# A change to a kernel

A Trainium2 kernel in Tile. Each change is traced through the code before it is run; then its result is given, and at the end why.

## The inputs

From the reference program:

~~~python
kernel_name = 'mk_gnn_resnorm_d1_gnn_r8_220b8f'
_drawn_inputs = setup_inputs
def setup_inputs(seed: int=0):
    np.random.seed(seed)
    _w = jnp.asarray
    def _rec_inputs():
        import jax
        import jax.numpy as jnp
        _gk = jax.random.key(seed)
        x = -0.0005121 + 1.001 * jax.random.normal(jax.random.fold_in(_gk, 1), (6250, 64), jnp.float32)
        _s = jax.random.randint(jax.random.fold_in(_gk, 2), (100000,), 0, 6250, jnp.int32)
        _d = jax.random.randint(jax.random.fold_in(_gk, 3), (100000,), 0, 6250, jnp.int32)
        _loop = jnp.arange(6250, dtype=jnp.int32)
        src = jnp.concatenate([_s, _d, _loop])
        dst = jnp.concatenate([_d, _s, _loop])
        _o = jnp.argsort(dst, stable=True)
        src = src[_o]
        dst = dst[_o]
        edge_attr_64 = -8.16379e-05 + 0.999858 * jax.random.normal(jax.random.fold_in(_gk, 11), (206250, 64), jnp.float32)
        return (x, src, dst, edge_attr_64)
    x, src, dst, edge_attr_64 = _rec_inputs()
    def _L0_gnn_setup():
        import jax, jax.numpy as jnp
        import numpy as np
        N = 6250
        EG = 200000
        IN = 64
        OUT = 64
        H = 4
        D = OUT // H
        key = jax.random.key(seed)
        ks = jax.random.split(key, 12)
        s = 1.0 / np.sqrt(IN)
        return {'x': jax.random.normal(ks[0], (N, IN), jnp.float32), 'edge_attr': jax.random.normal(ks[1], (EG, IN), jnp.float32), 'edge_index': jax.random.randint(ks[2], (2, EG), 0, N, jnp.int32), 'Wq': jax.random.uniform(ks[3], (OUT, IN), jnp.float32, -s, s), 'bq': jax.random.uniform(ks[4], (OUT,), jnp.float32, -s, s), 'Wk': jax.random.uniform(ks[5], (OUT, IN), jnp.float32, -s, s), 'bk': jax.random.uniform(ks[6], (OUT,), jnp.float32, -s, s), 'We': jax.random.uniform(ks[7], (OUT, IN), jnp.float32, -s, s), 'be': jax.random.uniform(ks[8], (OUT,), jnp.float32, -s, s), 'Wv': jax.random.uniform(ks[9], (OUT, IN), jnp.float32, -s, s), 'bv': jax.random.uniform(ks[10], (OUT,), jnp.float32, -s, s)}
    _L0_gnn_all = _L0_gnn_setup()
    _L0_gnn_in = {k: v for k, v in _L0_gnn_all.items() if k in ('Wq', 'bq', 'Wk', 'bk', 'We', 'be', 'Wv', 'bv')}
    del _L0_gnn_all
    return {'x': x, 'src': src, 'dst': dst, 'edge_attr_64': edge_attr_64, 'L0_gnn_Wq': _L0_gnn_in['Wq'], 'L0_gnn_bq': _L0_gnn_in['bq'], 'L0_gnn_Wk': _L0_gnn_in['Wk'], 'L0_gnn_bk': _L0_gnn_in['bk'], 'L0_gnn_We': _L0_gnn_in['We'], 'L0_gnn_be': _L0_gnn_in['be'], 'L0_gnn_Wv': _L0_gnn_in['Wv'], 'L0_gnn_bv': _L0_gnn_in['bv']}
def setup_inputs(seed=0):
    import zlib
    import numpy as np
    out = dict(_drawn_inputs(seed))
    spreads = {}
    factors = {'L0_gnn_bq': 2.919}
    for name, (base, spread) in spreads.items():
        noise = np.random.default_rng([zlib.crc32(name.encode()), seed]).standard_normal(out[name].shape)
        drawn = base * np.exp(spread * noise) if base else spread * noise
        out[name] = jnp.asarray(drawn.astype(out[name].dtype))
    for name, factor in factors.items():
        out[name] = (out[name] * factor).astype(out[name].dtype)
    return out
~~~

## The kernel

This version passes the check below. Parts that the changes do not touch are left out, as marked.

~~~python
from contextlib import ExitStack
import concourse.bass as bass
import concourse.tile as tile
from concourse import mybir
from concourse._compat import with_exitstack
F32 = mybir.dt.float32
BF16 = mybir.dt.bfloat16
I32 = mybir.dt.int32
AF = mybir.ActivationFunctionType
OP = mybir.AluOpType
AX = mybir.AxisListType
P = 128
N = 6250
C = 64
H = 4
D = C // H
E = 206250
T = -(-E // P)
G = 8
NG = -(-T // G)
STEPS = [(g, 2) for g in range(0, NG - 8, 2)] + [(g, 1) for g in range(NG - 8, NG)]
NS = len(STEPS)
NR2 = 112
ONES = NS - 8
WHOLE = NS - 2
LG = 2
RG = 16
NB = 50
NR = P * NB
RING = 8
STEP = 31
SLACK = 27
BATCHES = 16, 32, 42, 47
STORES = 16, 32, 42, 47, 48, 49
KEYS = 26 * 8
KEYBUFS = 2
W = 42
CB = 10
KVB = 5
TB = 4
PAD = N
SPARE = N + 1
TABLES = 4
BIG = N // P
REST = N - BIG * P
def tiles_of(g):
    return min(G, T - g * G)
def tiles_in(s):
    return sum(tiles_of(g) for g in groups_of(s))
def groups_of(s):
    return range(STEPS[s][0], STEPS[s][0] + STEPS[s][1])
BATCH = 4
UNITS = NB // 2
MOST = 5
LEAD = 6
XG = 5
def first_unit(g):
    return UNITS * ((g - LEAD) // 3) + (0, 9, 17)[(g - LEAD) % 3]
def when(k):
    return max(g for g in range(LEAD + 3 * k // UNITS + 3) if first_unit(g) <= k)
LAST = max(m for m in range(1, NG) if when(UNITS * m - 1) + 8 < NG)
BEGIN = [when(UNITS * m) for m in range(LAST)]
READY = [when(UNITS * m + UNITS - 1) for m in range(LAST)]
PICKED = [(READY[m] + 4, READY[m] + 5) for m in range(LAST)]
ALL_PICKED = {g for pair in PICKED for g in pair}
assert len(ALL_PICKED) == 2 * LAST and min(ALL_PICKED) > XG
assert all(BEGIN[m + 1] > BEGIN[m] + 1 for m in range(LAST - 1))
def place_of(g):
    s = max(s for s in range(NS) if STEPS[s][0] <= g)
    return s, (g - STEPS[s][0]) * G
def is_picked(g, j):
    return g in ALL_PICKED and j >= tiles_of(g) - 2
BLOCKS = (RING, 24, 4), (24, 40, READY[0] + 4), (40, BIG + 1, READY[0] + 6)
def about_where(g):
    return STEP * g + g // 32
def layer_norm(nc, pool, acc, p, b):
    mean = pool.tile([P, b], F32, name="mean")[:p]
    nc.vector.tensor_reduce(mean, acc, axis=AX.X, op=OP.add)
    nc.vector.tensor_scalar(mean, mean, 1.0 / C, None, op0=OP.mult)
    nc.vector.tensor_sub(acc, acc, mean[:, :, None].to_broadcast([p, b, C]))
    sq = pool.tile([P, b, C], F32, name="sq")[:p]
    nc.scalar.activation(sq, acc, AF.Square)
    var = pool.tile([P, b], F32, name="var")[:p]
    nc.vector.tensor_reduce(var, sq, axis=AX.X, op=OP.add)
    nc.vector.tensor_scalar(var, var, 1.0 / C, 1e-5, op0=OP.mult, op1=OP.add)
    nc.scalar.activation(var, var, AF.Sqrt)
    nc.vector.reciprocal(var, var)
    nc.vector.tensor_mul(acc, acc, var[:, :, None].to_broadcast([p, b, C]))
@with_exitstack
def tile_gnn(ctx: ExitStack, tc: tile.TileContext, x, x_blocks, by_rows, xT, wT, bias, beT, weT, eT, src, src_rows, dst,
             dst_rows, out):
    nc = tc.nc
    consts = ctx.enter_context(tc.tile_pool(name="consts", bufs=1))
    dram = ctx.enter_context(tc.tile_pool(name="dram", bufs=1, space=bass.MemoryType.DRAM))
    ctx.enter_context(tc.manual_schedule())
    x_blocks = x_blocks.rearrange("p (b c) -> p b c", c=C)
    out = out.rearrange("p (b c) -> p b c", c=C)
    kv_tab = dram.tile([NR, 2 * C], F32, name="kv_tab")
    q3_tab = dram.tile([NR, 3 * C], BF16, name="q3_tab")
    key_tab = dram.tile([NR2, 2 * G * P], BF16, name="key_tab")
    kv_v = kv_tab.rearrange("(p b) c -> p b c", p=P)
    q3_v = q3_tab.rearrange("(p b) (i c) -> p b i c", p=P, i=3)
    src_i = consts.tile([P, T], I32, name="src_i")
    dst_i = consts.tile([P, T], I32, name="dst_i")
    kvs = [consts.tile([P, 2 * G, 2 * C], F32, name=f"kv{i}") for i in range(KVB)]
    def kv_of(g):
        s = max(s for s in range(NS) if STEPS[s][0] <= g)
        j = (g - STEPS[s][0]) * G
        return kvs[s % KVB][:, j:j + G, :]
    diff = consts.tile([P, P], I32, name="diff")
    nc.gpsimd.iota(diff, pattern=[[1, P]], base=0, channel_multiplier=-1)
    row_i = consts.tile([P, 1], I32, name="row_i")
    nc.gpsimd.iota(row_i, pattern=[[0, 1]], base=0, channel_multiplier=1)
    ident = consts.tile([P, P], F32, name="ident")
    ident_b = consts.tile([P, P], BF16, name="ident_b")
    row = consts.tile([P, 1], F32, name="row")
    row3 = consts.tile([P, 1], F32, name="row3")
    from_row = consts.tile([P, 1], F32, name="from_row")
    upper = consts.tile([P, 1], F32, name="upper")
    half_b = consts.tile([P, 1], BF16, name="half_b")
    row_b = consts.tile([P, 1], BF16, name="row_b")
    minus_row3 = consts.tile([P, 1], F32, name="minus_row3")
    one_p = consts.tile([P, 1], F32, name="one_p")
    ones_b = consts.tile([3, P], BF16, name="ones_b")
    key = consts.tile([P, T, 2], BF16, name="key")
    key_i = consts.tile([P, KEYS], I32, name="key_i")
    base = consts.tile([2, NR2], I32, name="base")
    above = consts.tile([P, 7, 32], F32, name="above")
    below = consts.tile([P, 7, 32], F32, name="below")
    n_wide = consts.tile([1, 1], I32, name="n_wide")
    we_sb = consts.tile([P, 2 * C], F32, name="we_sb")
    be_p = consts.tile([3, G, C], BF16, name="be_p")
    wkv = consts.tile([P, 2, 2 * C], F32, name="wkv")
    w2 = consts.tile([P, 2 * C], F32, name="w2")
    bkv_p = consts.tile([3, BATCH, 2 * C], BF16, name="bkv_p")
    parts = consts.tile([P, NB // 2, 3, 2, C], BF16, name="parts")
    be_col = consts.tile([P, 1], F32, name="be_col")
    acc = consts.tile([P, RING, C], F32, name="acc")
    loads = ctx.enter_context(tc.tile_pool(name="loads", bufs=4))
    windows = ctx.enter_context(tc.tile_pool(name="windows", bufs=8))
    B = BIG + 1
    y = consts.tile([P, B, C], F32, name="y")
    y_flat = y.rearrange("p b c -> p (b c)")
    early = y_flat.bitcast(BF16)
    early_to = [early[:3 * W, k * G * P:(k + 1) * G * P].rearrange("p (j e) -> p j e", j=G) for k in range(4)]
    early_from = early[:, 4 * G * P:4 * G * P + BATCH * P]
    early_odd = y_flat[:, 2 * G * P + BATCH * P // 2:][:, :BATCH * P].bitcast(I32)
    ET, QW, at = {}, {}, {}
    SRC, FROM, ODD, KB, TO = ({} for _ in range(5))
    def fetch_edges(q):
        lo, hi = q * LG * G // 2, min((q + 1) * LG * G, T) // 2
        et = loads.tile([P, LG * G // 2, P], F32, name="et")
        nc.sync.dma_start(et[:, :hi - lo, :], eT[:, lo:hi, :])
        for g in range(q * LG, min((q + 1) * LG, NG)):
            ET[g] = et[:, (g % LG) * G // 2:(g % LG + 1) * G // 2, :]
    def fetch_queries(g):
        if g % RG == 0:
            for i in range(2):
                _, vs = nc.values_load_multi_w_load_instructions(
                    base[i:i + 1, g // 2:(g + RG) // 2], engines=[mybir.EngineType.SP], min_val=0,
                    max_val=N, skip_runtime_bounds_check_because="the least of some destinations")
                for k, v in enumerate(vs):
                    at[g + 2 * k + i] = v
        QW[g] = windows.tile([3 * W, C], BF16, name="qw")
        nc.sync.dma_start(QW[g], q3_tab[bass.ds(at[g], W), :].rearrange("n (i c) -> (n i) c", i=3))
    def fetch_sources(m, pool):
        if m < LAST:
            SRC[m] = pool.tile([P, BATCH * P], I32, name="srcs")
            nc.sync.dma_start(SRC[m], src_rows[m:m + 1, :].to_broadcast([P, BATCH * P]))
    def sources(m, from_, odd):
        if m < LAST:
            FROM[m], ODD[m] = from_, odd
            nc.scalar.activation(FROM[m], SRC[m], AF.Identity, bias=from_row, scale=0.5)
            nc.vector.tensor_scalar(ODD[m], SRC.pop(m), 1, None, op0=OP.bitwise_and)
    def fetch_keys(g, pool):
        kb = pool.tile([3 * W, 2 * G * P], BF16, name="kb", bufs=KEYBUFS)
        for i in range(2):
            KB[g + i] = kb[:, i * G * P:(i + 1) * G * P]
        return nc.sync.dma_start(kb, key_tab[g // 2:g // 2 + 1, :].to_broadcast([3 * W, 2 * G * P]))
    def onehot_rows(g, to):
        n = tiles_of(g)
        TO[g] = to
        nc.scalar.activation(TO[g][:, :n, :],
                             KB.pop(g)[:, :n * P].rearrange("p (j e) -> p j e", j=n),
                             AF.Square, bias=minus_row3[:3 * W])
    def onehot_rows_rest(g):
        n = tiles_of(g)
        nc.scalar.activation(TO[g][:, :n, :], TO[g][:, :n, :], AF.Relu, bias=one_p[:3 * W],
                             scale=-1.0)
    def keys(t0):
        n = min(KEYS, T - t0)
        nc.vector.tensor_scalar(key_i[:, :n], dst_i[:, t0:t0 + n], P - 1, None, op0=OP.bitwise_and)
        nc.vector.tensor_copy(key[:, t0:t0 + n], key_i[:, :n, None].to_broadcast([P, n, 2]))
    def gather_kv(g, j):
        t = g * G + j
        return nc.gpsimd.indirect_dma_start(
            out=kv_of(g)[:, j, :], out_offset=None, in_=kv_tab[:, :],
            in_offset=bass.IndirectOffsetOnAxis(ap=src_i[:, t:t + 1], axis=0))
    def lots(s):
        some = []
        for g in groups_of(s):
            js = [j for j in range(tiles_of(g)) if not is_picked(g, j)]
            some += [(g, js[:len(js) // 2]), (g, js[len(js) // 2:])]
        return some
    def alone(some):
        return [(g, [j]) for g, js in some for j in js]
    def behind(ins, other):
        tc.add_manual_dep(ins.ins, other.ins.name, mybir.DependencyInfo(
            mybir.DependencyClass.Sync, mybir.DependencyReason.DATA), reason="lots")
    def gather(lot):
        (g, js), after = lot
        for j in js:
            ins = gather_kv(g, j)
            if j == js[0]:
                behind(ins, after)
    with tc.tile_pool(name="nodes", bufs=1) as nodes, \
            tc.tile_pool(name="chunks", bufs=2) as chunks, \
            tc.tile_pool(name="npsum", bufs=4, space=bass.MemoryType.PSUM) as npsum:
        about_i = nodes.tile([NG // 2, 2], I32, name="about_i")
        nc.gpsimd.iota(about_i, pattern=[[STEP, 2]], base=0, channel_multiplier=2 * STEP)
        from_i = nodes.tile([P, 7, 32], I32, name="from_i")
        nc.gpsimd.iota(from_i, pattern=[[32 * STEP + 1, 7], [STEP, 32]], base=P - SLACK,
                       channel_multiplier=0)
        over_i = nodes.tile([P, 6], I32, name="over_i")
        nc.gpsimd.iota(over_i, pattern=[[-16, 6]], base=-16, channel_multiplier=1)
        three_i = nodes.tile([P, W], I32, name="three_i")
        nc.gpsimd.iota(three_i, pattern=[[-3, W]], base=-3, channel_multiplier=1)
        slots = [kv.rearrange("p t c -> p (t c)") for kv in kvs]
        x_nodes = slots[1][:, :30 * C], slots[3][:, :20 * C]
        src_x = nodes.tile([P, XG * G], I32, name="src_x")
        nc.scalar.dma_start(src_x, src[:, :XG * G])
        w_sb = nodes.tile([C + 1, 3 * C], F32, name="w_sb")
# ... lines 233 to 235 left out
        tab = tables.enter_context(tc.tile_pool(name="tables", bufs=1))
        xT_sb = tab.tile([C + 1, NR], F32, name="xT_sb")
        ones = tab.tile([NB - CB, P], F32, name="ones")
        ones_tab = dram.tile([NB - CB, P], F32, name="ones_tab")
        rows_i = tab.tile([NR2, 2, G * P], I32, name="rows_i")
        key_rows = tab.tile([NR2, 2, G * P], BF16, name="key_rows")
# ... lines 242 to 254 left out
        bkv_all = nodes.tile([P, 2 * C], F32, name="bkv_all")
        nc.sync.dma_start(bkv_all, bias[:, :2 * C].to_broadcast([P, 2 * C]))
        bkv_sb = nodes.tile([3, 2 * C], F32, name="bkv_sb")
        nc.sync.dma_start(bkv_sb, bias[:, :2 * C].to_broadcast([3, 2 * C]))
        be_sb = nodes.tile([3, C], F32, name="be_sb")
# ... lines 260 to 265 left out
        XS = [x_rows[:, g * G:(g + 1) * G, :] for g in range(XG - 1)]
        XS.append(nodes.tile([P, G, C], F32, name="xs"))
        first_tiles = [(g, j) for g in range(XG) for j in range(G)]
        mark = []
        def collect(g, j):
            ins = nc.gpsimd.indirect_dma_start(
                out=XS[g][:, j, :], out_offset=None, in_=x[:, :],
                in_offset=bass.IndirectOffsetOnAxis(ap=src_x[:, g * G + j:g * G + j + 1], axis=0))
            if mark:
                behind(ins, mark[-1])
        for _ in range(G):
            collect(*first_tiles.pop(0))
        about = nodes.tile([NG // 2, 2], F32, name="about")
        over = nodes.tile([P, 6], F32, name="over")
        more32 = nodes.tile([P, 1], F32, name="more32")
        three = nodes.tile([P, W], F32, name="three")
        def numbers():
            nc.vector.tensor_scalar(ident, diff, 0.0, None, op0=OP.is_equal)
            nc.vector.tensor_copy(ident_b, ident)
            nc.vector.tensor_copy(row, row_i)
        def expected():
            nc.vector.tensor_copy(about, about_i)
            nc.vector.tensor_scalar(over, over_i, -0.5, None, op0=OP.is_gt)
            nc.vector.tensor_reduce(more32, over, axis=AX.X, op=OP.add)
            nc.vector.tensor_scalar(about, about, more32[:NG // 2], None, op0=OP.add)
        def thirds_of():
            nc.vector.tensor_scalar(three, three_i, -0.5, None, op0=OP.is_gt)
            nc.vector.tensor_reduce(row3, three, axis=AX.X, op=OP.add)
            nc.vector.tensor_scalar(row3, row3, 3.0, None, op0=OP.mult)
            nc.vector.tensor_scalar(minus_row3, row3, -1.0, None, op0=OP.mult)
        def constants():
            nc.vector.tensor_scalar(from_row, row, -float(NB // 2), P + 0.75, op0=OP.mult, op1=OP.add)
            nc.vector.tensor_scalar(upper, row, C - 0.5, None, op0=OP.is_gt)
            nc.vector.tensor_copy(row_b, row_i)
            nc.vector.tensor_scalar(row_i, row_i, 1, None, op0=OP.arith_shift_right)
            nc.vector.tensor_scalar(half_b, row_i, P + 1.0, None, op0=OP.add)
            nc.vector.memset(one_p, 1.0)
            nc.vector.memset(ones_b, 1.0)
        def three_parts(out_, values, n, times):
            part = nodes.tile([3, n], BF16, name="part", bufs=2)
            mask = nodes.tile([3, 1], F32, name="mask", bufs=2)
            cut = nodes.tile([3, n], F32, name="cut", bufs=2)
            nc.vector.memset(cut, 0.0)
            for i in range(3):
                nc.vector.tensor_copy(part, values)
                nc.vector.tensor_scalar(mask, row[:3], float(i), None, op0=OP.is_equal)
                nc.vector.scalar_tensor_tensor(cut, part, mask, cut, op0=OP.mult, op1=OP.add)
                if i < 2:
                    nc.vector.tensor_sub(values, values, part)
            nc.vector.tensor_copy(out_, cut[:, None, :].to_broadcast([3, times, n]))
        def weights():
            nc.vector.tensor_scalar(wkv[:, :, :C], wkv[:, :, :C], 1.0 / D ** 0.5, None, op0=OP.mult)
            nc.vector.tensor_scalar(bkv_all[:, :C], bkv_all[:, :C], 1.0 / D ** 0.5, None, op0=OP.mult)
            nc.vector.tensor_add(w2, wkv[:, 0], wkv[:, 1])
            nc.vector.tensor_scalar(bkv_sb[:, :C], bkv_sb[:, :C], 1.0 / D ** 0.5, None, op0=OP.mult)
        most = nodes.tile([NR2, 2], F32, name="most")
        least = nodes.tile([NR2, 2], F32, name="least")
        def destinations():
            turned = npsum.tile([2, NR2], F32, name="ps")
# ... lines 325 to 328 left out
            off = nodes.tile([NG // 2, 2], F32, name="off")
            nc.vector.tensor_sub(about, least[:NG // 2], about)
            nc.vector.tensor_scalar(off, about, SLACK + 0.5, None, op0=OP.is_gt)
            nc.vector.tensor_add(most[:NG // 2], most[:NG // 2], off)
            nc.vector.tensor_scalar(off, about, -SLACK - 0.5, None, op0=OP.is_lt)
            nc.vector.tensor_add(most[:NG // 2], most[:NG // 2], off)
            wide = nodes.tile([NR2, 1], F32, name="wide")
            nc.vector.tensor_reduce(wide, most, axis=AX.X, op=OP.add)
            one = nodes.tile([NR2, 1], F32, name="one")
            nc.vector.memset(one, 1.0)
            for i in range(2):
                nc.vector.tensor_scalar(key_rows[:, i], rows_i[:, i], least[:, i:i + 1], 3.0,
                                        op0=OP.subtract, op1=OP.mult)
            return wide, one
        def masks():
            nc.vector.tensor_scalar(from_i, from_i, P - 1, None, op0=OP.bitwise_and)
            from_f = nodes.tile([P, 7, 32], F32, name="from_f")
            nc.vector.tensor_copy(from_f, from_i)
            nc.vector.tensor_scalar(above, from_f, row, None, op0=OP.is_le)
            nc.vector.tensor_scalar(below, from_f, row, None, op0=OP.is_gt)
        q3 = nodes.tile([P, NB, 3, C], BF16, name="q3")
        late = []
        def rest_of_q():
            q, two = late.pop(0)
            nc.scalar.activation(q3[:, two, 1], q, AF.Copy)
            nc.vector.tensor_sub(q3[:, two, 2], q, q3[:, two, 1])
        for i in range(NB // CB):
            bs = slice(i * CB, (i + 1) * CB)
            kv_sb = chunks.tile([P, CB, 2 * C], F32, name="kv_sb")
            for b in range(0, CB, 2):
                two = slice(i * CB + b, i * CB + b + 2)
                ps = npsum.tile([P, 2, 3 * C], F32, name="ps")
                for u in range(2):
                    c0 = (i * CB + b + u) * P
                    mark.append(nc.tensor.matmul(ps[:, u, :], xT_sb[:, c0:c0 + P], w_sb, start=True,
                                                 stop=True))
                nc.scalar.activation(kv_sb[:, b:b + 2, :], ps[:, :, :2 * C], AF.Copy)
                q = ps[:, :, 2 * C:]
                nc.scalar.activation(q3[:, two, 0], q, AF.Copy)
                nc.vector.tensor_sub(q, q, q3[:, two, 0])
                late.append((q, two))
                if len(late) > 1:
                    rest_of_q()
# ... lines 372 to 382 left out
                if place == (2, 4):
                    nc.vector.tensor_reduce(most, rows_i, axis=AX.X, op=OP.max)
                if place == (2, 8):
                    nc.vector.tensor_reduce(least, rows_i, axis=AX.X, op=OP.min)
# ... lines 387 to 413 left out
        pw = npsum.tile([1, 1], F32, name="ps")
# ... lines 415 to 418 left out
        late_pool = later.enter_context(tc.tile_pool(name="later", bufs=1))
# ... lines 420 to 428 left out
        def x_turned(g, h):
            tp = npsum.tile([P, 2, P], F32, name="tp", bufs=2)
            for u in range(2):
                j = 4 * h + 2 * u
                nc.tensor.transpose(tp[:, u, :], XS[g][:, j:j + 2, :].rearrange("p j c -> p (j c)"),
                                    ident)
            xe = nodes.tile([P, 2, P], F32, name="xe", bufs=2)
            nc.scalar.activation(xe, tp, AF.Copy)
            return xe
        def first_kv(g, h, xe):
            pv = npsum.tile([P, 4, 2 * C], F32, name="pv", bufs=2)
            for u in range(2):
                nc.tensor.matmul(pv[:, 2 * u:2 * u + 2, :], xe[:, u, :], wkv, start=True, stop=True)
            return nc.vector.tensor_add(kv_of(g)[:, 4 * h:4 * h + 4, :], pv,
                                        bkv_all[:, None, :].to_broadcast([P, 4, 2 * C]))
        def parts_of_x(i, part):
            us = slice(i * 5, (i + 1) * 5)
            xu = x_nodes[i // 3].rearrange("p (u t c) -> p u t c", t=2, c=C)[:, i % 3 * 5:][:, :5]
            if part == 2:
                nc.vector.tensor_sub(parts[:, us, 2], xu, parts[:, us, 1])
            else:
                nc.scalar.activation(parts[:, us, part], xu, AF.Copy)
                if part == 0:
                    nc.vector.tensor_sub(xu, xu, parts[:, us, 0])
# ... lines 453 to 481 left out
    def edge_values(pe, et, n):
        nc.tensor.matmul(pe[:, :n, :], ones_b, be_p[:, :n, :], start=True, stop=False,
                         skip_group_check=True)
        for u in range(n // 2):
            nc.tensor.matmul(pe[:, 2 * u:2 * u + 2, :], et[:, u, :], we_sb, start=False,
                             stop=u == n // 2 - 1, skip_group_check=True)
    rv = nc.values_load(n_wide[0:1, 0:1], min_val=0, max_val=NR2 * 4)
    with tc.If(rv == 0) as branch:
        with tc.tile_pool(name="work", bufs=2) as work, \
                tc.tile_pool(name="accp", bufs=1) as accp, \
                tc.tile_pool(name="fixed", bufs=1, space=bass.MemoryType.PSUM) as fixed, \
                tc.tile_pool(name="psum", bufs=1, space=bass.MemoryType.PSUM) as psum:
            OH, OF, EB, TERM, MSG, SCORE, HOT = ({} for _ in range(7))
            still = fixed.tile([P, 4 * P], F32, name="still")
# ... lines 496 to 500 left out
            room = fixed.tile([P, 4 * P], F32, name="room")
            pa = room[:, :3 * C]
            sum_ = room[:, 3 * C:4 * C]
            px = [fixed.tile([P, 4 * P], F32, name=f"pick{k}") for k in range(2)]
            xs = [accp.tile([P, 4 * P], F32, name=f"x{k}") for k in range(2)]
            ee = fixed.tile([P, G // 2, P], F32, name="ee")
            qq = fixed.tile([P, G // 2, P], F32, name="qq")
            qe = [fixed.tile([P, G, C], F32, name=f"qe{k}") for k in range(2)]
            def rooms_of(m):
                return px[m % 2].rearrange("p (j c) -> p j c", j=BATCH)
            def pairs(ap):
                return ap.rearrange("p (a b) -> p a b", b=2)
            def from_odd():
                return (work.tile([P, BATCH * P], BF16, name="from"),
                        work.tile([P, BATCH * P], I32, name="odd", bufs=3))
            def pieces(g):
                some, k, end = [], max(first_unit(g), 0), min(first_unit(g + 1), UNITS * LAST)
                while k < end:
                    some.append((k, min(end, k + MOST, (k // UNITS + 1) * UNITS)))
                    k = some[-1][1]
                return some
            def hots(k, end):
                m, lo, hi = k // UNITS, k % UNITS, (end - 1) % UNITS + 1
                HOT[k] = work.tile([P, MOST, BATCH * P], BF16, name="hot", bufs=5)
                shape = [P, hi - lo, BATCH * P // 2, 2]
                nc.vector.tensor_tensor(
                    HOT[k][:, :hi - lo].rearrange("p b (a c) -> p b a c", c=2),
                    pairs(FROM[m])[:, None].to_broadcast(shape),
                    block2[:, lo:hi, None, :].to_broadcast(shape), op=OP.is_equal)
            def by_two(todo):
                blocks = [(k, w, w + 1 == end) for k, end in todo for w in range(k, end)]
                return [blocks[i:i + 2] for i in range(0, len(blocks), 2)]
            def picks(todo):
                for k, w, last in todo:
                    hot = HOT.pop(k) if last else HOT[k]
                    m, u = w // UNITS, w % UNITS
                    for part in range(3):
                        product(px[m % 2], parts[:, u, part].rearrange("p t c -> p (t c)"),
                                         hot[:, w - k, :], start=u == 0 and part == 0,
                                         stop=u == UNITS - 1 and part == 2)
            def picked(m):
                nc.vector.scalar_tensor_tensor(xs[m % 2], ODD.pop(m), upper, px[m % 2], op0=OP.is_equal,
                                               op1=OP.mult)
            def picked_kv(m):
                rooms = rooms_of(m)
                product(rooms, ones_b, bkv_p, start=True, stop=False, skip_group_check=True)
                for j in range(BATCH):
                    product(rooms[:, j], xs[m % 2][:, j * P:(j + 1) * P], w2,
                                     start=False, stop=j == BATCH - 1, skip_group_check=True)
            def place_kv(m):
                for i, g in enumerate(PICKED[m]):
                    n = tiles_of(g)
                    nc.scalar.activation(kv_of(g)[:, n - 2:n, :], rooms_of(m)[:, 2 * i:2 * i + 2], AF.Copy)
            mark = []
            def product(*aps, **kw):
                mark.append(nc.tensor.matmul(*aps, **kw))
            def edges(g):
                n = tiles_of(g) // 2
                product(ee[:, :n, :], we_sb, ET[g][:, :n, :], start=True, stop=True)
            def biased(g):
                n = tiles_of(g) // 2
                EB[g] = work.tile([P, G // 2, P], F32, name="eb")
                nc.scalar.activation(EB[g][:, :n], ee[:, :n], AF.Identity, bias=be_col)
            def queries(g):
                n = tiles_of(g)
                for u in range(2):
                    product(qq[u * C:(u + 1) * C, :n // 2, :], QW[g], TO[g][:, u:n:2, :],
                                     start=True, stop=True)
            def terms(g):
                n = tiles_of(g) // 2
                TERM[g] = work.tile([P, G // 2, P], F32, name="term")
                nc.vector.tensor_mul(TERM[g][:, :n], EB.pop(g)[:, :n], qq[:, :n])
            def turn(g):
                for u in range(tiles_of(g) // 2):
                    nc.tensor.transpose(qe[g % 2][:, 2 * u:2 * u + 2, :].rearrange("p j c -> p (j c)"),
                                        TERM[g][:, u, :], ident)
            def onehot_edges(s):
                n, t0 = tiles_in(s), STEPS[s][0] * G
                if s <= ONES or (s - ONES) % 2 == 0:
                    OH[s] = work.tile([P, 2 * G, P], BF16, name="of")
                else:
                    OH[s] = OH[s - 1][:, G:]
                shape = [P, n, P // 2, 2]
                nc.vector.tensor_tensor(OH[s].rearrange("p t (a c) -> p t a c", c=2)[:, :n],
                                        pairs(col)[:, None].to_broadcast(shape),
                                        key[:, t0:t0 + n, None, :].to_broadcast(shape),
                                        op=OP.is_equal)
            def products(g):
                n = tiles_of(g)
                prod = work.tile([P, G, C], F32, name="prod", bufs=1)
                nc.vector.tensor_mul(prod[:, :n, :], kv_of(g)[:, :n, :C], qe[g % 2][:, :n, :])
                SCORE[g] = work.tile([P, G, H], F32, name="score", bufs=3)
                score = SCORE[g][:, :n]
                nc.vector.tensor_reduce(score, prod[:, :n, :].rearrange("p g (h d) -> p g h d", h=H),
                                        axis=AX.X, op=OP.add)
                nc.vector.tensor_scalar(score, score, -5.0, 5.0, op0=OP.max, op1=OP.min)
            def weigh(g):
                score = SCORE[g][:, :tiles_of(g)]
                nc.scalar.activation(score, score, AF.Exp)
            def message(g):
                s, k = place_of(g)
                n = tiles_of(g)
                if s < WHOLE:
                    if k == 0:
                        MSG[s] = work.tile([P, 2 * G, 3, C], BF16, name="msg")
                    to = qe[g % 2][:, :n, :]
                else:
                    MSG[s] = kvs[(s - 2) % KVB][:, G:, :C]
                    to = MSG[s][:, :n, :]
                nc.vector.tensor_mul(to.rearrange("p g (h d) -> p g h d", h=H),
                                     kv_of(g)[:, :n, C:].rearrange("p g (h d) -> p g h d", h=H),
                                     SCORE[g][:, :n, :, None].to_broadcast([P, n, H, D]))
            def part_of(g, i):
                s, k = place_of(g)
                n = tiles_of(g)
                return qe[g % 2][:, :n, :], MSG[s][:, k:k + n, i, :]
            def keep(g, i):
                left, part = part_of(g, i)
                nc.scalar.activation(part, left, AF.Copy)
            def take(g, i):
                left, part = part_of(g, i)
                nc.vector.tensor_sub(left if i == 0 else part_of(g, 2)[1], left, part)
            def widen(s):
                n = tiles_in(s)
                OF[s] = kvs[s % KVB][:, G:, :]
                nc.scalar.activation(OF[s][:, :n, :], OH[s][:, :n, :], AF.Copy)
            def pa_of(s):
                return {NS - 3: px[0][:, :3 * C], NS - 2: px[1][:, :C], NS - 1: ee[:, 0, :C]}.get(s, pa)
            def sums(s):
                n = tiles_in(s)
                for j in range(n):
                    product(pa_of(s), (OF if s >= WHOLE else OH)[s][:, j, :],
                            MSG[s][:, j].rearrange("p i c -> p (i c)") if s < WHOLE else MSG[s][:, j, :],
                            start=j == 0, stop=j == n - 1,
                                     skip_group_check=True)
            def slot_of(b):
                return acc[:, b, :] if b < RING else y[:, b, :]
            def mask_of(mask, s):
                g = STEPS[s][0]
                return mask[:, g // 32, g % 32:g % 32 + 1]
            def first_row(s):
                return about_where(STEPS[s][0]) - SLACK
            def add(s):
                b = first_row(s) // P
                what = pa_of(s)
                if s < WHOLE:
                    nc.vector.tensor_reduce(sum_, what.rearrange("p (i c) -> p c i", i=3), axis=AX.X,
                                            op=OP.add)
                    what = sum_
                for k, mask in ((b, above), (b + 1, below)):
                    if 0 <= k < BIG + 1:
                        slot = slot_of(k)
                        nc.vector.scalar_tensor_tensor(slot, what, mask_of(mask, s), slot,
                                                       op0=OP.mult, op1=OP.add)
            stats = accp.tile([P, B, 2], F32, name="stats")
            rstd = accp.tile([P, B], F32, name="rstd")
            due = {b: min([s for s in range(NS) if first_row(s) >= (b + 1) * P] + [NS])
                   for b in range(B)}
            assert due[B - 3] <= NS - 4 and due[B - 2] < NS and first_row(NS - 1) // P == B - 1
            assert BATCHES[-1] == B - 2
            def fetch_blocks(g):
                for lo, hi, when_ in BLOCKS:
                    if g == when_:
                        nc.sync.dma_start(y[:, lo:hi, :], x_blocks[:, lo:hi, :])
            def spreads(b):
                six = work.tile([P, 6], F32, name="six")
                nc.vector.bn_stats(six, slot_of(b))
                nc.vector.bn_aggr(stats[:, b, :], six)
            def roots(lo, hi):
                nc.vector.tensor_scalar(rstd[:, lo:hi], stats[:, lo:hi, 1], 1e-5, None, op0=OP.add)
                nc.scalar.activation(rstd[:, lo:hi], rstd[:, lo:hi], AF.Sqrt)
            def scales(lo, hi):
                nc.vector.reciprocal(rstd[:, lo:hi], rstd[:, lo:hi])
            def norm(b):
                nc.vector.tensor_scalar(y[:, b, :], slot_of(b), stats[:, b, 0:1], rstd[:, b:b + 1],
                                        op0=OP.subtract, op1=OP.mult)
                if b + 1 in STORES:
                    lo = max([0] + [k for k in STORES if k <= b])
                    nc.sync.dma_start(out[:, lo:b + 1, :], y[:, lo:b + 1, :])
            def last_add(s):
                nc.vector.scalar_tensor_tensor(y[:, B - 1, :], pa_of(s), mask_of(above, s), y[:, B - 1, :],
                                               op0=OP.mult, op1=OP.add)
            closed, scaled, normed = 0, 0, 0
            step_of = {g: s for s in range(NS) for g in groups_of(s)}
            ends = {groups_of(s)[-1]: s for s in range(NS)}
            fetch_sources(1, work)
            fetch_keys(4, work)
            fetch_edges(2)
            for g in range(2):
                edges(g)
                biased(g)
                queries(g)
                terms(g)
            turn(0)
            edges(2)
            biased(2)
            for mc in pieces(0):
                hots(*mc)
            for g in range(NG + 1):
                now, before = g < NG, g > 0
                todo, ahead = pieces(g), pieces(g + 1)
                going, where = [], []
                if g < 2:
                    going = alone(lots(4)[2 * g:2 * g + 2])
                elif now and step_of[g] + KVB - 1 < NS:
                    going = lots(step_of[g] + KVB - 1)
                    going = alone(going[:2] if g == groups_of(step_of[g])[0] else going[2:])
                if g % LG == 0 and g + 3 * LG < NG:
                    fetch_edges(g // LG + 3)
                if g + 1 in BEGIN[1:]:
                    fetch_sources(BEGIN.index(g + 1) + 1, work)
                if g + 4 < NG:
                    fetch_queries(g + 4)
                if g % 2 == 0 and g + 6 < NG:
                    fetch_keys(g + 6, work)
                done = [s for s in range(NS) if groups_of(s)[-1] + 2 == g]
                parted = now and step_of[g] < WHOLE
                fetch_blocks(g)
                if now:
                    products(g)
                    weigh(g)
                for mc in ahead[:1]:
                    hots(*mc)
                if now:
                    message(g)
                if g + 4 < NG:
                    onehot_rows(g + 4, work.tile([3 * W, G, P], BF16, name="to", bufs=4))
                if parted:
                    keep(g, 0)
                for mc in ahead[1:]:
                    hots(*mc)
                if parted:
                    take(g, 0)
                if g > groups_of(ONES - 1)[-1]:
                    for s in done:
                        add(s)
                if g - 1 in READY:
                    picked(READY.index(g - 1))
                where.append(mark[-1])
                if g + 3 < NG:
                    edges(g + 3)
                if g - 2 in READY:
                    picked_kv(READY.index(g - 2))
                    place_kv(READY.index(g - 2))
                where.append(mark[-1])
                for some in by_two(todo):
                    picks(some)
                    where.append(mark[-1])
                if g + 1 < NG:
                    turn(g + 1)
                if g + 2 < NG:
                    queries(g + 2)
                where.append(mark[-1])
                if g - 1 in ends and now:
                    sums(ends[g - 1])
                if g + 4 < NG:
                    onehot_rows_rest(g + 4)
                if parted:
                    keep(g, 1)
                if g + 3 < NG:
                    biased(g + 3)
                if g in BEGIN:
                    sources(BEGIN.index(g) + 1, *from_odd())
                for i, lot in enumerate(going):
                    gather((lot, where[i * len(where) // len(going)]))
                for h in ([g] if g < NG - 3 else []) + ([g + 1] if NG - 4 <= g < NG - 1 else []):
                    if h not in ends:
                        continue
                    s = ends[h]
                    t0 = STEPS[s][0] * G
                    for t in range(t0, t0 + tiles_in(s)):
                        if t and t % KEYS == 0:
                            keys(t)
                    onehot_edges(s)
                    if s >= WHOLE:
                        widen(s)
                if parted:
                    take(g, 1)
                if g <= groups_of(ONES - 1)[-1]:
                    for s in done:
                        add(s)
                if g + 2 < NG:
                    terms(g + 2)
                if done:
                    while closed < B - 2 and due[closed] <= done[-1] + 1:
                        spreads(closed)
                        closed += 1
                    if closed in BATCHES and closed > scaled:
                        roots(scaled, closed)
                        scales(scaled, closed)
                        scaled = closed
                    for _ in range(3):
                        if normed < scaled:
                            norm(normed)
                            normed += 1
            sums(NS - 1)
            spreads(B - 2)
            assert normed == B - 2
            roots(B - 2, B - 1)
            last_add(NS - 1)
            spreads(B - 1)
            roots(B - 1, B)
            scales(B - 2, B - 1)
            norm(B - 2)
            scales(B - 1, B)
            norm(B - 1)
    with branch.Else():
        sums = [dram.tile([NR, C], F32, name=f"sums{i}") for i in range(TABLES)]
        with tc.tile_pool(name="gconsts", bufs=1) as gc, \
                tc.tile_pool(name="gloads", bufs=3) as loads, \
                tc.tile_pool(name="ggath", bufs=3) as gath, \
                tc.tile_pool(name="gwork", bufs=1) as work, \
                tc.tile_pool(name="gpsum", bufs=2, space=bass.MemoryType.PSUM) as psum:
            zeros = gc.tile([P, CB * C], F32, name="zeros")
            nc.vector.memset(zeros, 0.0)
            for s in sums:
                for i in range(0, NB, CB):
                    nc.scalar.dma_start(s.rearrange("(p n) c -> p (n c)", p=P)[:, i * C:(i + CB) * C],
                                        zeros)
            q_tab = dram.tile([NR, C], F32, name="q_tab")
            q_sb = gc.tile([P, NB, C], F32, name="q_sb")
            parts = gc.tile([P, NB, 3, C], BF16, name="parts")
            nc.sync.dma_start(parts, q3_v)
            nc.vector.tensor_add(q_sb, parts[:, :, 1], parts[:, :, 2])
            nc.vector.tensor_add(q_sb, q_sb, parts[:, :, 0])
            nc.sync.dma_start(q_tab.rearrange("(p b) c -> p b c", p=P), q_sb)
            upto = gc.tile([P, P], F32, name="upto")
            nc.vector.tensor_scalar(upto, diff, 0.0, None, op0=OP.is_le)
            spare = gc.tile([P, 1], F32, name="spare")
            nc.vector.tensor_scalar(spare, row, float(SPARE), None, op0=OP.add)
            dst_f = gc.tile([P, T], F32, name="dst_f")
            nc.vector.tensor_copy(dst_f, dst_i)
            dst_s = gc.tile([P, T], F32, name="dst_s")
            nc.vector.tensor_scalar(dst_s, dst_f, spare, None, op0=OP.subtract)
            ET, Q, AGG, IDX = {}, {}, {}, {}
            def load(g):
                n = tiles_of(g) // 2
                ET[g] = loads.tile([P, G // 2, P], F32, name="get")
                nc.sync.dma_start(ET[g][:, :n, :], eT[:, g * G // 2:g * G // 2 + n, :])
            def gather(g, j):
                if j == 0:
                    Q[g] = gath.tile([P, G, C], F32, name="gq")
                t = g * G + j
                if g >= 2 * 4 or is_picked(g, j):
                    gather_kv(g, j)
                nc.gpsimd.indirect_dma_start(
                    out=Q[g][:, j, :], out_offset=None, in_=q_tab[:, :],
                    in_offset=bass.IndirectOffsetOnAxis(ap=dst_i[:, t:t + 1], axis=0))
            def scatter(g, j):
                nc.gpsimd.indirect_dma_start(
                    out=sums[(g * G + j) % TABLES][:, :],
                    out_offset=bass.IndirectOffsetOnAxis(ap=IDX[g][:, j:j + 1], axis=0),
                    in_=AGG[g][:, j, :], in_offset=None, compute_op=OP.add)
            def compute(g):
                n = tiles_of(g)
                t0 = g * G
                same = work.tile([P, G, P], F32, name="same")
                count = work.tile([P, G], F32, name="count")
                for b in range(n // 4):
                    pb = psum.tile([P, 4, P], F32, name="gpb")
                    for i in range(4):
                        t = t0 + 4 * b + i
                        nc.tensor.transpose(pb[:, i, :], dst_f[:, t:t + 1].to_broadcast([P, P]), ident)
                    for i in range(4):
                        j = 4 * b + i
                        nc.vector.scalar_tensor_tensor(
                            same[:, j, :], pb[:, i, :], dst_f[:, t0 + j:t0 + j + 1], upto,
                            op0=OP.is_equal, op1=OP.mult, accum_out=count[:, j:j + 1])
                rows = work.tile([P, G], F32, name="rows")
                nc.vector.scalar_tensor_tensor(rows[:, :n], count[:, :n], 1.0, dst_s[:, t0:t0 + n],
                                               op0=OP.is_equal, op1=OP.mult)
                IDX[g] = work.tile([P, G], I32, name="idx", bufs=3)
                nc.vector.tensor_scalar(IDX[g][:, :n], rows[:, :n], spare, None, op0=OP.add)
                pe = psum.tile([P, G, C], F32, name="gpe")
                edge_values(pe, ET[g], n)
                prod = work.tile([P, G, C], F32, name="gprod")
                nc.vector.tensor_mul(prod[:, :n, :], kv_of(g)[:, :n, :C], Q[g][:, :n, :])
                nc.vector.tensor_mul(prod[:, :n, :], prod[:, :n, :], pe[:, :n, :])
                score = work.tile([P, G, H], F32, name="gscore")
                nc.vector.tensor_reduce(score[:, :n, :],
                                        prod[:, :n, :].rearrange("p g (h d) -> p g h d", h=H),
                                        axis=AX.X, op=OP.add)
                nc.vector.tensor_scalar(score[:, :n, :], score[:, :n, :], -5.0, 5.0,
                                        op0=OP.max, op1=OP.min)
                nc.scalar.activation(score[:, :n, :], score[:, :n, :], AF.Exp)
                AGG[g] = work.tile([P, G, C], F32, name="agg", bufs=2)
                msg = work.tile([P, G, C], F32, name="gmsg")
# ... lines 888 to 890 left out
                pa = psum.tile([P, G, C], F32, name="gpa")
# ... lines 892 to 894 left out
            for g in range(2):
                load(g)
                for j in range(tiles_of(g)):
                    gather(g, j)
            for g in range(NG + 1):
                if g + 2 < NG:
                    load(g + 2)
                if g < NG:
                    compute(g)
                for j in range(G):
                    if g + 2 < NG and j < tiles_of(g + 2):
                        gather(g + 2, j)
                    if g and j < tiles_of(g - 1):
                        scatter(g - 1, j)
        with tc.tile_pool(name="last", bufs=1) as last:
            B = BIG + 1
            acc = last.tile([P, B, C], F32, name="gacc")
            nc.sync.dma_start(acc, x_blocks)
            for i, s in enumerate(sums):
                part = last.tile([P, B, C], F32, name="part", bufs=2)
# ... lines 915 to 919 left out
def kernel(x, src, dst, edge_attr_64, L0_gnn_Wq, L0_gnn_bq, L0_gnn_Wk, L0_gnn_bk,
# ... lines 921 to 924 left out
    def padded(a, n, value=0):
        a = np.asarray(a)
        return np.concatenate([a, np.full((n - a.shape[0], *a.shape[1:]), value, a.dtype)])
    def whole(a):
        return np.ascontiguousarray(np.asarray(a))
    x = whole(x)
    edges = padded(edge_attr_64, P * T).reshape(T // 2, 2, P, C)
    arrays = {
        "in_x": x,
# ... lines 934 to 940 left out
        "in_weT": whole(np.asarray(L0_gnn_We).T),
        "in_eT": whole(edges.transpose(1, 3, 0, 2)).reshape(P, T // 2, P),
        "in_src": whole(padded(src, P * T).reshape(T, P).T),
        "in_src_rows": padded(src, P * T).reshape(T, P)[
# ... lines 945 to 950 left out
    args = [nc.dram_tensor(n, a.shape, mybir.dt.from_np(a.dtype), kind="ExternalInput").ap()
            for n, a in arrays.items()]
    args.append(nc.dram_tensor("out", (P, (BIG + 1) * C), F32, kind="ExternalOutput").ap())
    with tile.TileContext(nc) as tc:
        tile_gnn(tc, *args)
    result = np.asarray(run_bass_kernel_spmd(nc, [arrays], core_ids=[0]).results[0]["out"])
    return whole(result.reshape(P, BIG + 1, C).transpose(1, 0, 2).reshape(P * (BIG + 1), C)[:N])
~~~

## The check

Each version is built for the chip and then run in the instruction-level simulator with its race detector on. The run must end, and the outputs must be finite and agree with the reference within bounds. A version can fail by a data race, a semaphore race, a deadlock, NaN or inf, wrong values, a read of memory that it has not written, or a refusal by the build. The simulator fills memory that was never written with NaN and refuses most reads of bytes that still belong to an earlier tile. Tile gives a tile its slot at its first write; tiles of one tag take their slots in the order in which the code first writes them, while other ready work may be reordered; a deadlock over slots is found when the kernel is built.

## Change 1, to the kernel above

~~~diff
--- before.py
+++ after.py
@@ -55,9 +55,9 @@
 LEAD = 6
 XG = 5
 def first_unit(g):
-    return UNITS * ((g - LEAD) // 3) + (0, 9, 17)[(g - LEAD) % 3]
+    return 7 * (g - LEAD)
 def when(k):
-    return max(g for g in range(LEAD + 3 * k // UNITS + 3) if first_unit(g) <= k)
+    return LEAD + k // 7
 LAST = max(m for m in range(1, NG) if when(UNITS * m - 1) + 8 < NG)
 BEGIN = [when(UNITS * m) for m in range(LAST)]
 READY = [when(UNITS * m + UNITS - 1) for m in range(LAST)]
@@ -716,9 +716,14 @@
                 done = [s for s in range(NS) if groups_of(s)[-1] + 2 == g]
                 parted = now and step_of[g] < WHOLE
                 fetch_blocks(g)
+                where.append(mark[-1])
+                if g + 3 < NG:
+                    edges(g + 3)
                 if now:
                     products(g)
                     weigh(g)
+                if g + 3 < NG:
+                    biased(g + 3)
                 for mc in ahead[:1]:
                     hots(*mc)
                 if now:
@@ -736,9 +741,6 @@
                         add(s)
                 if g - 1 in READY:
                     picked(READY.index(g - 1))
-                where.append(mark[-1])
-                if g + 3 < NG:
-                    edges(g + 3)
                 if g - 2 in READY:
                     picked_kv(READY.index(g - 2))
                     place_kv(READY.index(g - 2))
@@ -757,8 +759,6 @@
                     onehot_rows_rest(g + 4)
                 if parted:
                     keep(g, 1)
-                if g + 3 < NG:
-                    biased(g + 3)
                 if g in BEGIN:
                     sources(BEGIN.index(g) + 1, *from_odd())
                 for i, lot in enumerate(going):
~~~

### Trace

1. Hunks in diff order.
 - `first_unit(g)` becomes `7 * (g - LEAD)` and `when(k)` becomes `LEAD + k // 7`. These feed LAST, BEGIN, READY, PICKED, BLOCKS, `pieces`, and so tags `hot`, `from`, `odd`, `srcs` and banks `px`.
 - `where.append`, `edges(g + 3)` (PE into `ee`) move before `products(g)`.
 - `biased(g + 3)` (ScalarE, `ee` to tag `eb`) moves after `weigh(g)`.
 - The old places of both are removed.

2. Constants. T=1612, NG=202, UNITS=25. LAST needs 6+(25m-1)//7+8 < 202: m=52 gives 6+185+8=199, m=53 gives 203, so LAST=52. BEGIN = 6, 9, 13, 16, 20, 23, ...; READY = 9, 13, 16, 20, 23, 27, ..., 191. `first_unit(when(k))` = 7*(k//7) <= k, so the pair agrees. Gaps of both lists are 3 or 4, so PICKED holds 104 distinct groups, from 13 to 196; each assert holds.

3. New shape: READY[0] = BEGIN[1] = 9, so one group can span two batches. Units of g=9 are 21..27, split `(21,25),(25,28)`. Of g=13, 49..55: `(49,50),(50,55),(55,56)`, three pieces. Do five `hot` slots suffice, since `hots` of `ahead` precede `picks(todo)`? With the boundary at offset 1 or 6 there are three pieces, otherwise two. Boundaries lie 25 units apart, so adjacent groups of 7 cannot both hold one. At most 3+2=5 are live, and a sixth follows picks of an earlier trip. The last group, 191, has units 1295..1299, one piece. Slots suffice exactly.

4. Is FROM written before a spanning group's hots? Hots for batch 1 are issued at g=8; `sources(1)` runs at g=6. For batch 2, at g=12; `sources(2)` at g=9. Generally BEGIN[m] <= BEGIN[m+1]-3. Tag `from` has two slots: at g=9 FROM[2] is made, FROM[1] is live, and FROM[0] had its last hots at g=8. A later trip, BEGIN[5]=23, makes FROM[6] while FROM[4] ended its hots at g=22. This closes. `srcs` is fetched one trip ahead, consumed next trip.

5. ODD lives longer: `picked(m)` runs at READY[m]+1, which can be BEGIN[m+1]+1. At g=13 ODD[3] is written while ODD[1] (read at g=14) and ODD[2] are live: three, and the tag has `bufs=3`. ODD[0] is in `early_odd`, read at g=10. At g=16, ODD[4] takes ODD[1]'s slot, already read at 14. No slot wait points forward.

6. `px` banks: in g=9 batch 0 stops in px[0], batch 1 starts in px[1], separate PSUM tiles. Batch 2 reuses px[0] at g=13; `picked(0)` is at 10, `picked_kv(0)` and `place_kv(0)` at 11. In general the reuse comes at BEGIN[m+2] >= READY[m]+3. The Trainium skill says a start flag clears only its own bank's bits, so px[1]'s open sum is untouched by px[0]'s group.

7. `place_kv` at READY+2 fills groups READY+4 and READY+5, two trips before use. `PICKED` drives both gather (through `is_picked`) and place, so tiles not picked are gathered. Last place is at 193, before px is borrowed for sums of steps 102 and 103 (groups 199, 200).

8. BLOCKS move to trips 13 and 15. `early_from` covers blocks 32..35 and is last read at g=8; `early_odd` covers 36..43, last read at 10. Adds need block 24 only from about g=96, so the later load still precedes them.

9. Does the earlier `edges(g + 3)` find its operand? At g=0, ET[3] comes from the q=1 fetch in lines not printed, and the old order used it in the same trip. At even g the fetch covers g+6 and g+7. `ee` was last read by `biased(g + 2)` one trip before. At the last, g=198 makes edges(201); `sums(104)` uses `ee` after that read.

10. `eb` has two slots: biased(g+3) now comes earlier but still after terms(g+1) at the end of trip g-1. Live are g+2 and g+3. At g=0, EB[3] takes EB[1]'s slot, freed by terms(1) before the loop. Scalar waits only for edges, which on PE follows only the prior trip's work, so no cycle forms. `where` gets a product that already exists, so `behind` points backward.

11. Host selection for `in_src_rows` is partly left out; nothing printed fixes it to the old schedule. The riskiest access is the three-piece `hot` write at g=12, closed by the 3+2 count against `bufs=5`; next is `odd`, exactly three of three. No fault follows, so a pass is forecast.

Verdict before the run: it passes the check (chance of passing: 89 in 100).

### Result

The version passed the check. It also gave the right result on a Trainium2 chip.

## Why change 1 passed

A near version deadlocked:

~~~text
DeadlockException: Deadlock detected!
Tile from_4021 (needed by I-4023, InstActivation from kernel.py::173) is waiting for a slot of tag 'from' (without tag= or offset=, a tile's tag is its name) of pool 'work' (bufs=2); all of that tag's slots are held by from_3480, from_3765.
Tile et_4237 (needed by I-4238, InstDMACopy from kernel.py::153) is waiting for a slot of tag 'et' (without tag= or offset=, a tile's tag is its name) of pool 'loads' (bufs=4); all of that tag's slots are held by et_3878, et_4060, et_601, et_603.
If the tiles on a line above must be live at the same time, raise bufs= for their tag or give some of them another tag.
[cut]
~~~

From that version to this one:

~~~diff
--- before.py
+++ after.py
@@ -58,5 +58,5 @@
     return 7 * (g - LEAD)
 def when(k):
-    return max(g for g in range(LEAD + 3 * k // UNITS + 3) if first_unit(g) <= k)
+    return LEAD + k // 7
 LAST = max(m for m in range(1, NG) if when(UNITS * m - 1) + 8 < NG)
 BEGIN = [when(UNITS * m) for m in range(LAST)]
~~~

`when(k)` must name the group whose picks really contain unit k. BEGIN, READY and PICKED all come from it, while the work is cut by `first_unit`. Here `LEAD + k // 7` is the exact inverse of `7 * (g - LEAD)`. So batch m-1 has its last `hots` in trip 5 + (25m-1)//7, at most BEGIN[m]-1, and `sources` makes FROM[m+1] in trip BEGIN[m]. Two `from` slots are then enough.

The near version kept `range(LEAD + 3 * k // UNITS + 3)`, a bound for 25 units per three groups. It caps the answer at 8 + 3k//25, while seven units per group need 6 + k//7. The cap gives READY[3] = 19 instead of 20 and BEGIN[7] = 29 instead of 31. The lag grows. At BEGIN[8] = 32, FROM[9] needs the slot of FROM[7], whose last `hots` is the first piece of trip 33; VectorE reaches it without any ScalarE work that stands after that write, so this wait alone closes no cycle. At BEGIN[9] = 35, where 38 is due, FROM[10] needs the slot of FROM[8], whose last `hots` comes in trip 37, behind `message(36)`; that multiply needs `weigh(36)`, ScalarE work that the code places after the write of FROM[10]. Under `tc.manual_schedule()` each engine issues its instructions in code order, so the build finds a cycle: the message says `from_4021` waits while `from_3480` and `from_3765` hold both slots. That these are FROM[10], FROM[8] and FROM[9] is likely; the message gives no batch numbers, but `et_4060`, fetched at the top of an even trip, comes only 39 numbers after `from_4021`, which puts that tile in an odd trip such as 35. The `et` line is likely the jam behind it. By the code, `picked(3)` would also read `px` a trip's picks too early; not run.

The trace in hindsight. Step 2 decided it: it checked that `first_unit` and `when` agree, and step 4 carried this to the two `from` slots, with FROM[4] ending at trip 22 before FROM[6] at 23. Steps 3 and 5 recount correctly: five `hot` tiles of five, three `odd` tiles of three.

Step 10 is false in "Scalar waits only for edges": `biased(g + 3)` also waits for `terms(g + 1)` on VectorE to free the `eb` slot. That multiply stands in the prior trip, so no cycle forms.

The pass settles the doubts over ET[3] in step 9 and the left-out `in_src_rows` in step 11, both of which rested on unprinted lines.

To carry over. When a change replaces the formula that spreads work over loop trips, check that its inverse, with any search bound left from the old rate, still agrees at late indices, and recount the slots of tiles made on that schedule.
